# A change to a kernel

A Trainium2 kernel in raw Bass. Each change is traced through the code before it is run; then its result is given, and at the end why.

## The inputs

The reference program's inputs, by name, type and shape:

~~~text
x: float32 [32, 56, 56, 256]
L0_conv_dw_kernel: float32 [3, 3, 1, 256]
L0_conv_dw_bias: float32 [256]
L0_conv_pw_kernel: float32 [1, 1, 256, 256]
L0_conv_pw_bias: float32 [256]
L0_conv_gamma: float32 [256]
L0_conv_beta: float32 [256]
L0_conv_moving_mean: float32 [256]
L0_conv_moving_var: float32 [256]
L1_conv_w1: float32 [512, 512]
L1_conv_b1: float32 [512]
L1_conv_w2: float32 [512]
L1_conv_b2: float32 []
L1_conv_w_y: float32 [256]
~~~

## The kernel

This version passes the check below. Parts that the changes do not touch are left out, as marked.

~~~python
import numpy as np
from contextlib import ExitStack
import concourse.bass as bass
from concourse import mybir
B, H, W, C = 32, 56, 56, 256
HID = 512
P = 128
CK = C // P
NB = 16
HALVES = B // NB
WI = P // NB
T = W // WI
COLS = W * NB
PADX = 2
RROW = (W + 2 * PADX) * NB
# ... lines 16 to 30 stand in the diff
OUT_OF_RANGE = B * H * W
def ring_point(r, i):
    if i < 0 or i >= max(1, 8 * r):
        return None
# ... lines 35 to 43 left out
        for level in range(STAGE_LEVELS * s, STAGE_LEVELS * (s + 1)):
            seq += [(level, g) for g in range(GROUPS - 1 - s, -1, -1)]
    return seq
def shape_tables():
# ... lines 48 to 52 left out
    coef = np.zeros((P, TILES * WIN), np.float32)
    wrap = np.zeros((P, LEVELS // BODY_LEVELS), np.float32)
    img = np.arange(B)
    for c, (level, g) in enumerate(tile_sequence()):
        for q in range(Q):
            r = RINGS - Q + 1 - Q * g + q
            rows = slice(B * q, B * (q + 1))
# ... lines 60 to 63 left out
            t = level + 1
            at = ring_point(r, t) if r >= 1 and g < GROUPS else None
            if at is None:
                continue
            y, x = at
            near = [where[p] for p in ((y - 1, x), (y + 1, x), (y, x - 1), (y, x + 1)) if p in where]
            before = [p for p in near if p < (r, t)]
# ... lines 71 to 83 stand in the diff
        side[:, j] = 1.0 / np.where(wi == edge, inner - 1, inner)
# ... lines 85 to 93 stand in the diff
            return ctx.enter_context(nc.sbuf_tensor(name, shape, dt))
        def sem(name):
            return ctx.enter_context(nc.semaphore(name))
        x_tok = sb("x_tok", [P, X_SLOTS, T * C])
        relu_rows = sb("relu_rows", [P, R_SLOTS, CK, RROW])
        dw_rows = sb("dw_rows", [P, D_SLOTS, CK, DROW])
        nsum = sb("nsum", [P, N_SLOTS, CK, COLS])
        gn_out = sb("gn_out", [P, O_SLOTS, T, 2 * C])
        ident = sb("ident", [P, P])
# ... lines 103 to 110 stand in the diff
        b2_col = sb("b2_col", [P, 1])
        side_sb = sb("side_sb", [P, 4])
        bias_rows = sb("bias_rows", [P, C + HID], bf16)
# ... lines 114 to 124 stand in the diff
        assert TILES * WIN + GROUPS * HIST * 2 <= R_SLOTS * CK * RROW
        dd = dw_rows[:, :, :, :].rearrange("p a b c -> p (a b c)")
        row_sb = dd[0:1, 0:TILES * Q].bitcast(i32)
        oo = gn_out[:, :, :, :].rearrange("p a b c -> p (a b c)")
        def part(n, k, size):
            at = part.at
# ... lines 131 to 142 stand in the diff
        o = 9 * C
        w1b = su[:, o:o + CK * HID].rearrange("p (k n) -> p k n", k=CK); o += CK * HID
        pw_t = su[:, o:o + CK * C].rearrange("p (k n) -> p k n", k=CK); o += CK * C
        dwb_b = su[:, o:o + CK * P].rearrange("p (k n) -> p k n", k=CK); o += CK * P
        cst_b = su[:, o:o + CK * P].rearrange("p (k n) -> p k n", k=CK); o += CK * P
# ... lines 148 to 153 stand in the diff
        psum = ctx.enter_context(nc.psum_tensor("psum", [P, 8, 512], f32))
        x_ps = psum[:, 0:2, :].rearrange("p a n -> p (a n)")
        cv_ps = psum[:, 2:4, :]
        CH = COLS // 2
        x_in = [sem(f"x_in{i}") for i in range(X_SLOTS)]
        wts_in = sem("wts_in")
        setup_pe, setup_v, setup_a, setup_p = sem("setup_pe"), sem("setup_v"), sem("setup_a"), sem("setup_p")
        x_transposed = sem("x_transposed")
        row_ready = sem("row_ready")
        centre_ready = sem("centre_ready")
        centre_read = sem("centre_read")
        conv_step = sem("conv_step")
        dw_ready = sem("dw_ready")
        nsum_ready = sem("nsum_ready")
        gn_ready = sem("gn_ready")
        gn_copied = sem("gn_copied")
# ... lines 170 to 190 stand in the diff
        out_rows = out.rearrange("b h w c -> (b h w) c")
        N_W = 17
        def row_steps(eng, step):
            with eng.Fori(0, HALVES) as h:
                for k in range(UNROLL):
                    step(h, k, k)
                with eng.Fori(1, H // UNROLL) as j:
                    for k in range(UNROLL):
                        step(h, j * UNROLL + k, UNROLL + k)
                for k in range(H, LAST_STEP + 1):
                    step(h, k, k)
        def levels(eng, tile):
            c0 = 1
# ... lines 204 to 217 stand in the diff
            bc = lambda a, n: a.partition_broadcast(P)
            loads = [
                (gam, bc(gamma, C)), (bet, bc(beta, C)), (mme, bc(mmean, C)), (mva, bc(mvar, C)),
# ... lines 221 to 227 stand in the diff
            for dst, src in loads:
                sp.dma_start(dst, src).then_inc(wts_in, 16)
            for k in range(CK):
                sp.dma_start(taps[:, k, :], dwk.rearrange("a b o (k p) -> k p (a b o)", p=P)[k],
                             allow_slow_non_contiguous=True).then_inc(wts_in, 16)
            sp.dma_start(dwb_c, dwb.rearrange("(k p) -> p k", p=P),
                         allow_slow_non_contiguous=True).then_inc(wts_in, 16)
            sp.wait_ge(setup_pe, 7)
            def step(h, k, kk):
                if kk < H:
# ... lines 238 to 245 stand in the diff
                             ).then_inc(stored[zz % O_SLOTS], 16)
            with sp.Fori(0, HALVES) as h:
                for k in range(UNROLL):
                    step(h, k, k)
                with sp.Fori(1, H // UNROLL) as j:
                    for k in range(UNROLL):
                        step(h, j * UNROLL + k, UNROLL + k)
                for k in range(H, LAST_STEP + 3):
                    step(h, k, k)
            for i in range(O_SLOTS):
                sp.wait_ge(stored[i], 16 + 16 * HALVES * (H // O_SLOTS))
            sp.dma_start(row_sb, load_row).then_inc(tabs_in, 16)
# ... lines 258 to 275 stand in the diff
            pool.memset(relu_rows[:, :, :, :], 0.0)
            pool.memset(dw_rows[:, :, :, :], 0.0)
            pool.memset(s_col[:, :], 0.0).then_inc(setup_p, 1)
            pool.wait_ge(setup_p, 2)
            pool.affine_select(out=ident[:, :], in_=ident[:, :], compare_op=ALU.not_equal, fill=1.0,
                               base=0, pattern=[[-1, P]], channel_multiplier=1).then_inc(setup_p, 1)
            for i in range(O_SLOTS):
# ... lines 283 to 313 stand in the diff
                act.sem_inc(stored[i], 16)
# ... lines 315 to 380 stand in the diff
            def link(ins):
                done[0] += 1
                ins.then_inc(setup_v, 1)
                dve.wait_ge(setup_v, done[0])
            dve.wait_ge(wts_in, 16 * (N_W + 1))
            link(dve.tensor_scalar(t0, mva, EPS, None, ALU.add))
# ... lines 387 to 408 left out
            link(dve.tensor_tensor(cst, cst, psum[:, 0, 0:C], ALU.add))
            assert done[0] == SETUP_CST
            dve.wait_ge(setup_pe, 2)
            link(dve.tensor_copy(pw_t[:, 0, :], psum[:, 1, 0:C]))
            link(dve.tensor_copy(pw_t[:, 1, :], psum[:, 1, C:2 * C]))
            link(dve.tensor_copy(cst_b, psum[:, 2, 0:C].rearrange("p (k n) -> p k n", k=CK)))
# ... lines 415 to 422 stand in the diff
            link(dve.tensor_copy(brow[:, 0:C], cst))
            link(dve.tensor_tensor(brow[:, C:C + HID], b1_r, psum[:, 7, :], ALU.add))
            for i, p in enumerate((0, 32, 64)):
                link(dve.tensor_copy(bias_rows[p:p + 1, :], brow[p:p + 1, :]))
                if i < 2:
                    for p2 in (0, 32, 64)[i + 1:]:
                        link(dve.tensor_copy(bias_rows[p2:p2 + 1, :], brow[p2:p2 + 1, :]))
                        link(dve.tensor_tensor(brow2[p2:p2 + 1, :], brow[p2:p2 + 1, :],
                                               bias_rows[p2:p2 + 1, :], ALU.subtract))
                        link(dve.tensor_copy(brow[p2:p2 + 1, :], brow2[p2:p2 + 1, :]))
            assert done[0] == SETUP_V
            dve.sem_inc(dw_ready, 1)
# ... lines 435 to 488 stand in the diff
                    step(h, k, k)
                first = half_ops(UNROLL)
                body = half_ops(2 * UNROLL) - first
                with dve.Fori(1, H // UNROLL) as j:
                    ops["n"] = h * HALF_OPS + (first - body) + j * body
                    for k in range(UNROLL):
                        step(h, j * UNROLL + k, UNROLL + k)
                ops["n"] = h * HALF_OPS + half_ops(H)
                for k in range(H, LAST_STEP + 1):
# ... lines 498 to 560 stand in the diff
            for k in range(CK):
                last = pe.matmul(psum[:, 0, 0:C], dwb_b[:, k, :], pw[:, k, :], start=k == 0, stop=k == CK - 1)
            last.then_inc(setup_pe, 1)
            pe.wait_ge(setup_v, SETUP_CST)
            for k in range(CK):
                for m in range(CK):
                    pe.transpose(psum[:, 1, C * m + P * k:C * m + P * (k + 1)], pw[:, k, P * m:P * (m + 1)], ident[:, :])
            for k in range(CK):
                pe.transpose(psum[:, 2, P * k:P * (k + 1)], cst[:, P * k:P * (k + 1)], ident[:, :])
                last = pe.transpose(psum[:, 2, C + P * k:C + P * (k + 1)], wy_row[:, P * k:P * (k + 1)], ident[:, :])
            last.then_inc(setup_pe, 1)
            pe.wait_ge(setup_v, SETUP_T)
            for k in range(CK):
                for m in range(CK):
                    last = pe.matmul(psum[:, 4 + k, :], pw_t[:, m, P * k:P * (k + 1)], w1b[:, m, :],
                                     start=m == 0, stop=m == CK - 1)
            last.then_inc(setup_pe, 1)
            for bank, lhs in ((6, wy_b), (7, cst_b)):
                for m in range(CK):
                    last = pe.matmul(psum[:, bank, :], lhs[:, m, :], w1b[:, m, :], start=m == 0, stop=m == CK - 1)
                last.then_inc(setup_pe, 1)
            pe.wait_ge(setup_v, SETUP_V)
# ... lines 583 to 589 stand in the diff
                pe.wait_ge(row_ready, 1 + h * (2 * H) + 2 * k + c)
                for t in range(T):
                    last = pe.transpose(x_ps[:, P * t:P * (t + 1)],
                                        x_tok[:, kk % X_SLOTS, t * C + c * P:t * C + (c + 1) * P], ident[:, :])
                last.then_inc(x_transposed, 1)
            def centre_taps(h, y, yy, c):
                pe.wait_ge(row_ready, 1 + h * (2 * H) + 2 * y + 2)
                pe.wait_ge(centre_read, 1 + h * (2 * H) + 2 * y + c)
                for half in range(2):
                    for kx in range(3):
                        at = 2 * kx * NB + half * CH
                        last = pe.matmul(cv_ps[:, half, 0:CH], diag[:, c, kx, :],
                                         relu_rows[:, yy % R_SLOTS, c, at:at + CH], start=kx == 0, stop=kx == 2)
                last.then_inc(centre_ready, 1)
            def to_tokens(h, z, zz, i):
                if i == 0:
                    pe.wait_ge(nsum_ready, h * H + z + 1)
                pe.wait_ge(gn_copied, 1 + h * (4 * H) + (4 * z + i - 1 if zz or i else 0))
                for t in range(2 * i, min(2 * i + 2, T)):
                    bank = 4 + 2 * (i % 2) + t % 2
                    pe.matmul(psum[:, bank, 0:C], pick[:, :], bias_rows[:, 0:C], start=True, stop=False)
                    for c in range(CK):
                        pe.matmul(psum[:, bank, 0:C], dw_rows[:, zz % D_SLOTS, c, NB + P * t:NB + P * (t + 1)],
                                  pw[:, c, :], start=False, stop=c == CK - 1)
                    for c in range(CK):
                        last = pe.transpose(psum[:, bank, C + P * c:C + P * (c + 1)],
# ... lines 616 to 676 stand in the diff
           "L1_conv_w1", "L1_conv_b1", "L1_conv_w2", "L1_conv_b2", "L1_conv_w_y"]
def kernel(**inputs):
    import concourse.bacc as bacc
# ... lines 680 to 685 left out
    for n, a in named:
        arrays[n] = a
        aps.append(nc.dram_tensor(n, a.shape, mybir.dt.from_np(a.dtype), kind="ExternalInput").ap())
# ... lines 689 to 693 left out
~~~

## The check

Each version is built for the chip and then run in the instruction-level simulator with its race detector on. The run must end, and the outputs must be finite and agree with the reference within bounds. A version can fail by a data race, a semaphore race, a deadlock, NaN or inf, wrong values, a read of memory that it has not written, or a refusal by the build. The simulator fills memory that was never written with NaN and refuses most reads of bytes that still belong to an earlier tile.

## Change 1, to the kernel above

~~~diff
--- before.py
+++ after.py
@@ -16,15 +16,17 @@
 DROW = (W + 2) * NB
 R_SLOTS, D_SLOTS, X_SLOTS, N_SLOTS, O_SLOTS = 8, 4, 2, 2, 2
 UNROLL = 8
-LAST_STEP = H + 4
+LAST_STEP = H + 5
 EPS = 1e-3
 RINGS = H // 2
 Q = P // B
 GROUPS = RINGS // Q
 LEVELS = 8 * RINGS
 STAGE_LEVELS = LEVELS // GROUPS
-BODY_LEVELS = 4
+BODY_LEVELS = 8
+U_SLOTS, TILE_SLOTS, OUT_SLOTS, AHEAD = 4, 8, 4, 2
 TILES = 1 + sum(STAGE_LEVELS * (GROUPS - s) for s in range(GROUPS))
+WRAP_LEVEL = 6
 WIN = 13
 PAD = 7
 HIST = PAD + LEVELS + 1
@@ -71,13 +73,14 @@
             for r2, i2 in before:
                 if t == 8 * r - 1 and i2 == 0:
                     assert before.count((r, 0)) == 1 and before.count((r - 1, 0)) == 1
-                    assert level % BODY_LEVELS == 2 and g == GROUPS - 1 - level // STAGE_LEVELS
+                    assert level % BODY_LEVELS == WRAP_LEVEL and g == GROUPS - 1 - level // STAGE_LEVELS
                     wrap[rows, level // BODY_LEVELS] = 1.0 / len(near)
                     continue
                 d = t - i2
                 assert (r2 == r and d == 1) or (r2 == r - 1 and 1 <= d <= 7)
                 col = WIN - 2 if r2 == r else WIN - 1 - 2 * (d - 1)
-                coef[rows, c * WIN + col] = 1.0 / len(near)
+                n = GROUPS - level // STAGE_LEVELS
+                coef[rows, (c - n + 1 + 2 * g) * WIN + col] = 1.0 / len(near)
     side = np.zeros((P, 4), np.float32)
     wi = np.arange(P) // NB
     for j, (edge, inner) in enumerate(((0, 4), (WI - 1, 4), (0, 3), (WI - 1, 3))):
@@ -85,9 +88,11 @@
     return load_row, store_row, coef, wrap, side
 def build(nc, x, dwk, dwb, pwk, pwb, gamma, beta, mmean, mvar, w1, b1, w2, b2, wy,
           load_row, store_row, coef, wrap, side, scratch, out):
-    f32, bf16, i32 = mybir.dt.float32, mybir.dt.bfloat16, mybir.dt.int32
+    f32, f32r = mybir.dt.float32, mybir.dt.float32r
+    bf16, i32 = mybir.dt.bfloat16, mybir.dt.int32
     ALU = mybir.AluOpType
     ACT = mybir.ActivationFunctionType
+    AX = mybir.AxisListType
     ctx = ExitStack()
     with ctx:
         def sb(name, shape, dt=f32):
@@ -103,8 +108,10 @@
         pw = sb("pw", [P, CK, C])
         taps = sb("taps", [P, CK, 9])
         diag = sb("diag", [P, CK, 3, P])
-        w1_g = sb("w1_g", [P, CK, HID])
-        w1_n = sb("w1_n", [P, CK, HID])
+        w1_hi = sb("w1_hi", [P, 2 * CK, HID], f32r)
+        w1_lo = sb("w1_lo", [P, 2 * CK, HID], f32r)
+        u_hi = sb("u_hi", [P, U_SLOTS, 2 * C], f32r)
+        u_lo = sb("u_lo", [P, U_SLOTS, 2 * C], f32r)
         v_row = sb("v_row", [P, HID])
         w2_row = sb("w2_row", [P, HID])
         wy_row = sb("wy_row", [P, C])
@@ -114,11 +121,11 @@
         pick = sb("pick", [P, P], bf16)
         store_idx = sb("store_idx", [P, TILES], i32)
         s_col = sb("s_col", [P, GROUPS])
-        y_col = sb("y_col", [P, 2])
+        y_lvl = sb("y_lvl", [P, 2, GROUPS])
         wrap_tmp = sb("wrap_tmp", [P, 1])
-        win_tmp = sb("win_tmp", [P, WIN])
+        win_tmp = sb("win_tmp", [P, GROUPS, WIN])
         wrap_sb = sb("wrap_sb", [P, LEVELS // BODY_LEVELS])
-        idx_col = sb("idx_col", [P, 4], i32)
+        idx_col = sb("idx_col", [P, OUT_SLOTS], i32)
         rr = relu_rows[:, :, :, :].rearrange("p a b c -> p (a b c)")
         coef_sb = rr[:, 0:TILES * WIN]
         hist = rr[:, TILES * WIN:TILES * WIN + GROUPS * HIST * 2].rearrange("p (g n) -> p g n", g=GROUPS)
@@ -131,12 +138,11 @@
             part.at += k * size
             return oo[:, at:at + k * size].rearrange("p (k n) -> p k n", k=k)
         part.at = 0
-        x_tile = part("x_tile", 4, 2 * C)
-        u_t = part("u_t", 2, 2 * C)
+        x_tile = part("x_tile", TILE_SLOTS, 2 * C)
         pre_s = part("pre_s", 2, HID)
         th = part("th", 2, HID)
-        o_tile = part("o_tile", 4, C)
-        prod = part("prod", 1, HID)
+        o_tile = part("o_tile", OUT_SLOTS, C)
+        prod = x_tok[:, 0, 0:HID]
         assert part.at <= O_SLOTS * T * 2 * C
         su = gn_out[:, :, :, :].rearrange("p a b c -> p (a b c)")
         gam, bet, mme, mva, pwb_r, inv, cst, t0, t1 = (su[:, C * i:C * (i + 1)] for i in range(9))
@@ -148,6 +154,7 @@
         wy_b = su[:, o:o + CK * P].rearrange("p (k n) -> p k n", k=CK); o += CK * P
         b1_r = su[:, o:o + HID]; o += HID
         dwb_c = su[:, o:o + CK]; o += CK
+        w1a = su[:, o:o + CK * HID].rearrange("p (k n) -> p k n", k=CK); o += CK * HID
         brow = x_tok[:, 0, 0:C + HID]
         brow2 = x_tok[:, 0, C + HID:2 * (C + HID)]
         assert o <= O_SLOTS * T * 2 * C
@@ -170,21 +177,23 @@
         stored = [sem(f"stored{i}") for i in range(O_SLOTS)]
         tabs_in = sem("tabs_in")
         hist_zero = sem("hist_zero")
-        tile_in = [sem(f"tile_in{i}") for i in range(4)]
+        tile_in = [sem(f"tile_in{i}") for i in range(TILE_SLOTS)]
         u_ready = sem("u_ready")
-        ut_ready = sem("ut_ready")
+        hi_ready = sem("hi_ready")
+        lo_ready = sem("lo_ready")
         pre_ready = sem("pre_ready")
         pres_ready = sem("pres_ready")
         th_ready = sem("th_ready")
         y_ready = sem("y_ready")
         hist_ready = sem("hist_ready")
+        win_ready = sem("win_ready")
         s_ready = sem("s_ready")
         wrap_step = sem("wrap_step")
         out_ready = sem("out_ready")
         idx_ready = sem("idx_ready")
         out_stored = sem("out_stored")
         pool_gate = sem("pool_gate")
-        tile_out = [sem(f"tile_out{i}") for i in range(4)]
+        tile_out = [sem(f"tile_out{i}") for i in range(OUT_SLOTS)]
         x_v = x.rearrange("b h (w t) c -> h b w (t c)", t=T)
         sc_rows = scratch.rearrange("h w b t n -> (h w b t) n")
         sc_v = scratch.rearrange("h w (b a) t n -> h (w b) a (t n)", a=HALVES)
@@ -204,14 +213,20 @@
             for s in range(GROUPS):
                 n = GROUPS - s
                 iters = STAGE_LEVELS // BODY_LEVELS
-                with eng.Fori(0, iters) as it:
+                def body(it):
                     for l in range(BODY_LEVELS):
                         for j in range(n):
-                            k = l * n + j
-                            tile(c0 + k + it * (BODY_LEVELS * n), c0 + k,
-                                 (c0 + k) // 4 + it * n, s * STAGE_LEVELS + it * BODY_LEVELS + l,
-                                 n, j, l, s * iters + it)
+                            cc = c0 + l * n + j
+                            tile(cc + it * (BODY_LEVELS * n), cc, it,
+                                 s * STAGE_LEVELS + it * BODY_LEVELS + l, n, j, l, s * iters + it)
+                last_stage = s == GROUPS - 1
+                with eng.Fori(0, iters - last_stage) as it:
+                    body(it)
+                if last_stage:
+                    body(iters - 1)
                 c0 += STAGE_LEVELS * n
+        def times(cc, it, n, slots):
+            return cc // slots + it * (BODY_LEVELS * n // slots)
         block = ctx.enter_context(nc.Block())
         @block.sync
         def _(sp):
@@ -221,7 +236,7 @@
                 (pwb_r, bc(pwb, C)), (wy_row[:, :], bc(wy, C)), (w2_row[:, :], bc(w2, HID)),
                 (b1_r, bc(b1, HID)), (b2_col[:, :], bc(b2, 1)),
                 (pw[:, :, :], pwk.rearrange("a b (k p) n -> p (a b k) n", p=P)),
-                (w1_g[:, :, :], w1[0:C, :].rearrange("(k p) n -> p k n", p=P)),
+                (w1a, w1[0:C, :].rearrange("(k p) n -> p k n", p=P)),
                 (w1b, w1[C:2 * C, :].rearrange("(k p) n -> p k n", p=P)),
                 (side_sb[:, :], side), (store_idx[:, :], store_row), (wrap_sb[:, :], wrap),
             ]
@@ -238,8 +253,8 @@
                     sp.wait_ge(x_transposed, 1 + h * (2 * H) + (2 * k - 2 if kk >= 2 else 0))
                     sp.dma_start(x_tok[:, kk % X_SLOTS, :],
                                  x_v[k, bass.ds(h, NB, HALVES), :, :]).then_inc(x_in[kk % X_SLOTS], 16)
-                if kk >= 7:
-                    store(h, k - 7, kk - 7)
+                if kk >= 8:
+                    store(h, k - 8, kk - 8)
             def store(h, z, zz):
                 sp.wait_ge(gn_copied, 1 + h * (4 * H) + 4 * z + 4)
                 sp.dma_start(sc_v[z, :, h, :], gn_out[:, zz % O_SLOTS, :, :].rearrange("p t n -> p (t n)")
@@ -258,18 +273,18 @@
             sp.dma_start(coef_sb, coef).then_inc(tabs_in, 16)
             sp.wait_ge(tabs_in, 32)
             regs = [sp.alloc_register(f"row{q}") for q in range(Q)]
-            def load(c, cc, per_slot, *_):
+            def load(c, cc, *_):
                 sp.load(regs, row_sb[0:1, bass.ds(c * Q, Q)])
                 sp.wait_ge(out_ready, c + 1)
                 for q in range(Q):
                     row = sp.snap(regs[q], min_val=0, max_val=(H * WI - 1) * B * T + T - 1)
-                    sp.dma_start(x_tile[B * q:B * (q + 1), cc % 4, :],
-                                 sc_rows[bass.ds(row, B, T), :]).then_inc(tile_in[cc % 4], 16)
-            load(0, 0, 0)
+                    sp.dma_start(x_tile[B * q:B * (q + 1), cc % TILE_SLOTS, :],
+                                 sc_rows[bass.ds(row, B, T), :]).then_inc(tile_in[cc % TILE_SLOTS], 16)
+            load(0, 0)
             levels(sp, load)
         @block.gpsimd
         def _(pool):
-            pool.sem_inc(out_stored, 4)
+            pool.sem_inc(out_stored, OUT_SLOTS)
             pool.memset(ident[:, :], 0.0).then_inc(setup_p, 1)
             pool.memset(pick[:, :], 0.0)
             pool.memset(bias_rows[:, :], 0.0)
@@ -283,31 +298,30 @@
                 pool.wait_ge(stored[i], 16 + 16 * HALVES * (H // O_SLOTS))
             pool.memset(hist, 0.0).then_inc(hist_zero, 1)
             pool.wait_ge(wts_in, 16 * (N_W + 1))
-            def store(c, cc, per_slot, *_):
+            def store(c, cc, it, level, n, *_):
+                slot = cc % OUT_SLOTS
                 pool.wait_ge(out_stored, c + 1)
                 pool.sem_inc(pool_gate, 1)
-                pool.tensor_copy(idx_col[:, cc % 4:cc % 4 + 1], store_idx[:, bass.ds(c, 1)]).then_inc(idx_ready, 1)
+                pool.tensor_copy(idx_col[:, slot:slot + 1], store_idx[:, bass.ds(c, 1)]).then_inc(idx_ready, 1)
                 pool.wait_ge(idx_ready, c + 1)
                 pool.sem_inc(pool_gate, 1)
-                pool.wait_ge(out_ready, 4 + c + 1)
+                pool.wait_ge(out_ready, TILE_SLOTS + c + 1)
                 pool.sem_inc(pool_gate, 1)
-                pool.indirect_dma_start(out_rows, bass.IndirectOffsetOnAxis(idx_col[:, cc % 4:cc % 4 + 1], 0),
-                                        o_tile[:, cc % 4, :], None, bounds_check=OUT_OF_RANGE - 1,
-                                        oob_is_err=False).then_inc(tile_out[cc % 4], 16)
+                pool.indirect_dma_start(out_rows, bass.IndirectOffsetOnAxis(idx_col[:, slot:slot + 1], 0),
+                                        o_tile[:, slot, :], None, bounds_check=OUT_OF_RANGE - 1,
+                                        oob_is_err=False).then_inc(tile_out[slot], 16)
                 if cc:
-                    before = per_slot if cc % 4 else per_slot - 1
-                    pool.wait_ge(tile_out[(cc - 1) % 4], 16 * (before + 1))
+                    pool.wait_ge(tile_out[(cc - 1) % OUT_SLOTS], 16 * (times(cc - 1, it, n, OUT_SLOTS) + 1))
                     pool.sem_inc(out_stored, 1)
-            store(0, 0, 0)
+            store(0, 0, 0, 0, 0)
             levels(pool, store)
-            for i in range(4):
-                pool.wait_ge(tile_out[i], 16 * len(range(i, TILES, 4)))
+            for i in range(OUT_SLOTS):
+                pool.wait_ge(tile_out[i], 16 * len(range(i, TILES, OUT_SLOTS)))
         @block.scalar
         def _(act):
             act.wait_ge(setup_v, 1)
             act.activation(t1, t0, ACT.Sqrt).then_inc(setup_a, 1)
             act.sem_inc(row_ready, 1)
-            act.sem_inc(ut_ready, 2)
             act.sem_inc(th_ready, 2)
             act.sem_inc(gn_copied, 1)
             for i in range(O_SLOTS):
@@ -315,66 +329,58 @@
             act.wait_ge(setup_p, 3)
             act.wait_ge(setup_pe, 7)
             act.wait_ge(setup_v, SETUP_V)
+            def relu(h, k, kk, c):
+                act.wait_ge(x_transposed, 1 + h * (2 * H) + 2 * k + c + 1)
+                if c == 0:
+                    act.wait_ge(dw_ready, 1 + h * H + (k - 5 if kk >= 6 else 0))
+                act.activation(relu_rows[:, kk % R_SLOTS, c, PADX * NB:PADX * NB + COLS].rearrange(
+                                   "p (w t b) -> p t b w", t=T, b=NB),
+                               x_ps[:, 0:COLS].rearrange("p (t b w) -> p t b w", b=NB, w=WI),
+                               ACT.Relu).then_inc(row_ready, 1)
+            def copy_out(h, z, zz, i):
+                edge = zz in (0, H - 1)
+                tiles = range(2 * i, min(2 * i + 2, T))
+                act.wait_ge(gn_ready, 1 + h * (4 * H) + 4 * z + i + 1)
+                if i == 0:
+                    act.wait_ge(stored[zz % O_SLOTS], 16 + h * (8 * H) + 8 * (z - zz % 2))
+                bank = 4 + 2 * (i % 2)
+                act.activation(gn_out[:, zz % O_SLOTS, tiles[0]:tiles[-1] + 1, 0:C],
+                               psum[:, bank:bank + len(tiles), 0:C], ACT.Copy)
+                inner = [t for t in tiles if t not in (0, T - 1)]
+                for t in tiles:
+                    if t in (0, T - 1):
+                        col = (2 if edge else 0) + (t == T - 1)
+                        last = act.activation(gn_out[:, zz % O_SLOTS, t, C:2 * C],
+                                              psum[:, bank + t % 2, C:2 * C], ACT.Copy,
+                                              scale=side_sb[:, col:col + 1])
+                if inner:
+                    b0 = bank + inner[0] % 2
+                    last = act.activation(gn_out[:, zz % O_SLOTS, inner[0]:inner[-1] + 1, C:2 * C],
+                                          psum[:, b0:b0 + len(inner), C:2 * C], ACT.Copy,
+                                          scale=1.0 / (3 if edge else 4))
+                last.then_inc(gn_copied, 1)
             def step(h, k, kk):
-                if kk < H:
-                    for c in range(CK):
-                        act.wait_ge(x_transposed, 1 + h * (2 * H) + 2 * k + c + 1)
-                        if c == 0:
-                            act.wait_ge(dw_ready, 1 + h * H + (k - 5 if kk >= 6 else 0))
-                        act.activation(relu_rows[:, kk % R_SLOTS, c, PADX * NB:PADX * NB + COLS].rearrange(
-                                           "p (w t b) -> p t b w", t=T, b=NB),
-                                       x_ps[:, 0:COLS].rearrange("p (t b w) -> p t b w", b=NB, w=WI),
-                                       ACT.Relu).then_inc(row_ready, 1)
-                z, zz = k - 5, kk - 5
-                if 0 <= zz < H:
-                    edge = zz in (0, H - 1)
-                    for i in range(4):
-                        tiles = range(2 * i, min(2 * i + 2, T))
-                        act.wait_ge(gn_ready, 1 + h * (4 * H) + 4 * z + i + 1)
-                        if i == 0:
-                            act.wait_ge(stored[zz % O_SLOTS], 16 + h * (8 * H) + 8 * (z - zz % 2))
-                        bank = 4 + 2 * (i % 2)
-                        act.activation(gn_out[:, zz % O_SLOTS, tiles[0]:tiles[-1] + 1, 0:C],
-                                       psum[:, bank:bank + len(tiles), 0:C], ACT.Copy)
-                        inner = [t for t in tiles if t not in (0, T - 1)]
-                        for t in tiles:
-                            if t in (0, T - 1):
-                                col = (2 if edge else 0) + (t == T - 1)
-                                last = act.activation(gn_out[:, zz % O_SLOTS, t, C:2 * C],
-                                                      psum[:, bank + t % 2, C:2 * C], ACT.Copy,
-                                                      scale=side_sb[:, col:col + 1])
-                        if inner:
-                            b0 = bank + inner[0] % 2
-                            last = act.activation(gn_out[:, zz % O_SLOTS, inner[0]:inner[-1] + 1, C:2 * C],
-                                                  psum[:, b0:b0 + len(inner), C:2 * C], ACT.Copy,
-                                                  scale=1.0 / (3 if edge else 4))
-                        last.then_inc(gn_copied, 1)
+                for c in range(CK):
+                    if kk < H:
+                        relu(h, k, kk, c)
+                    if 0 <= kk - 6 < H:
+                        copy_out(h, k - 6, kk - 6, 2 * c)
+                        copy_out(h, k - 6, kk - 6, 2 * c + 1)
             row_steps(act, step)
-            def copy_u(c, cc):
+            def high_part(c, cc):
                 act.wait_ge(u_ready, c + 1)
                 act.wait_ge(pre_ready, c + 1)
-                act.activation(u_t[:, cc % 2, :], psum[:, cc % 2, :], ACT.Copy).then_inc(ut_ready, 1)
-            def tile(c, cc, *_, ahead=2):
-                if ahead:
-                    copy_u(c + ahead, cc + ahead)
+                act.activation(u_hi[:, cc % U_SLOTS, :], psum[:, cc % 4, :], ACT.Copy).then_inc(hi_ready, 1)
+            def tile(c, cc, *_):
+                if not isinstance(c, int) or c + AHEAD < TILES:
+                    high_part(c + AHEAD, cc + AHEAD)
                 act.wait_ge(pres_ready, 4 + c + 1)
                 act.wait_ge(y_ready, c + 1)
                 act.activation(th[:, cc % 2, :], pre_s[:, cc % 2, :], ACT.Tanh).then_inc(th_ready, 1)
-            copy_u(0, 0)
-            copy_u(1, 1)
+            for c in range(AHEAD):
+                high_part(c, c)
             tile(0, 0)
-            c0 = 1
-            for s in range(GROUPS):
-                n = GROUPS - s
-                per, iters = BODY_LEVELS * n, STAGE_LEVELS // BODY_LEVELS
-                last_stage = s == GROUPS - 1
-                with act.Fori(0, iters - last_stage) as it:
-                    for k in range(per):
-                        tile(c0 + k + it * per, c0 + k)
-                if last_stage:
-                    for k in range(TILES - per, TILES):
-                        tile(k, k, ahead=2 if k + 2 < TILES else 0)
-                c0 += STAGE_LEVELS * n
+            levels(act, tile)
         @block.vector
         def _(dve):
             done = [0]
@@ -415,8 +421,10 @@
             link(dve.tensor_copy(wy_b, psum[:, 2, C:2 * C].rearrange("p (k n) -> p k n", k=CK)))
             assert done[0] == SETUP_T
             dve.wait_ge(setup_pe, 3)
-            for k in range(CK):
-                link(dve.tensor_copy(w1_n[:, k, :], psum[:, 4 + k, :]))
+            for k in range(2 * CK):
+                w = w1a[:, k, :] if k < CK else psum[:, 2 + k, :]
+                link(dve.tensor_copy(w1_hi[:, k, :], w))
+                link(dve.tensor_tensor(w1_lo[:, k, :], w, w1_hi[:, k, :].bitcast(f32), ALU.subtract))
             dve.wait_ge(setup_pe, 4)
             link(dve.tensor_copy(v_row[:, :], psum[:, 6, :]))
             dve.wait_ge(setup_pe, 5)
@@ -435,54 +443,74 @@
             dve.sem_inc(centre_read, 1)
             dve.sem_inc(pres_ready, 4)
             dve.sem_inc(y_ready, 2)
-            dve.sem_inc(s_ready, GROUPS)
-            dve.sem_inc(out_ready, 4)
+            dve.sem_inc(s_ready, 1)
+            dve.sem_inc(lo_ready, 4)
+            dve.sem_inc(out_ready, TILE_SLOTS)
             ops = {"n": 0}
             HALF_OPS = half_ops()
             def chain(ins):
                 ops["n"] = ops["n"] + 1
                 ins.then_inc(conv_step, 1)
                 return ops["n"]
+            def conv_chain(h, y, yy, c):
+                dst = dw_rows[:, yy % D_SLOTS, c, NB:NB + COLS]
+                steps = []
+                for ky in (0, 2):
+                    if not 0 <= yy + 2 * (ky - 1) < H:
+                        continue
+                    for kx in range(3):
+                        src = relu_rows[:, (yy + 2 * (ky - 1)) % R_SLOTS, c, 2 * kx * NB:2 * kx * NB + COLS]
+                        w = taps[:, c, 3 * ky + kx:3 * ky + kx + 1]
+                        steps.append((src, w))
+                def one(i, src, w):
+                    if i == 0:
+                        dve.wait_ge(centre_ready, h * (2 * H) + 2 * y + c + 1)
+                        return dve.scalar_tensor_tensor(
+                            out=dst.rearrange("p (a n) -> p a n", a=2),
+                            in0=src.rearrange("p (a n) -> p a n", a=2), scalar=w,
+                            in1=cv_ps[:, :, 0:CH], op0=ALU.mult, op1=ALU.add)
+                    return dve.scalar_tensor_tensor(out=dst, in0=src, scalar=w, in1=dst, op0=ALU.mult, op1=ALU.add)
+                for i, (src, w) in enumerate(steps):
+                    n = chain(one(i, src, w))
+                    yield
+                    dve.wait_ge(conv_step, n)
+                    if i == 0:
+                        dve.sem_inc(centre_read, 1)
+            def sum_chain(h, z, zz):
+                dst = nsum[:, zz % N_SLOTS, :, :]
+                dve.wait_ge(gn_ready, 1 + h * (4 * H) + (4 * (z - 1) if zz >= 2 else 0))
+                mid = dw_rows[:, zz % D_SLOTS, :, :]
+                n = chain(dve.tensor_tensor(dst, mid[:, :, 0:COLS], mid[:, :, 2 * NB:2 * NB + COLS], ALU.add))
+                for dz in (-1, 1):
+                    if 0 <= zz + dz < H:
+                        yield
+                        dve.wait_ge(conv_step, n)
+                        n = chain(dve.tensor_tensor(dst, dst, dw_rows[:, (zz + dz) % D_SLOTS, :, NB:NB + COLS], ALU.add))
+                yield
+                dve.wait_ge(conv_step, n)
+                dve.sem_inc(nsum_ready, 1)
             def step(h, k, kk):
-                y, yy = k - 3, kk - 3
+                y, yy, z, zz = k - 3, kk - 3, k - 5, kk - 5
+                first, second = [], []
                 if 0 <= yy < H:
-                    kys = [ky for ky in (0, 2) if 0 <= yy + 2 * (ky - 1) < H]
-                    for c in range(CK):
-                        dst = dw_rows[:, yy % D_SLOTS, c, NB:NB + COLS]
-                        def src(ky, kx):
-                            r = (yy + 2 * (ky - 1)) % R_SLOTS
-                            return relu_rows[:, r, c, 2 * kx * NB:2 * kx * NB + COLS]
-                        rows = [(ky, kx) for ky in kys for kx in range(3)]
-                        for i, (ky, kx) in enumerate(rows):
-                            w = taps[:, c, 3 * ky + kx:3 * ky + kx + 1]
-                            if i == 0:
-                                dve.wait_ge(centre_ready, h * (2 * H) + 2 * y + c + 1)
-                                if c == 0:
-                                    dve.wait_ge(row_ready, 1 + h * (2 * H) + (2 * y + 6 if yy + 2 < H else 2 * H))
-                                    dve.wait_ge(gn_ready, 1 + h * (4 * H) + (4 * (y - 3) if yy >= 4 else 0))
-                                n = chain(dve.scalar_tensor_tensor(
-                                    out=dst.rearrange("p (a n) -> p a n", a=2),
-                                    in0=src(ky, kx).rearrange("p (a n) -> p a n", a=2), scalar=w,
-                                    in1=cv_ps[:, :, 0:CH], op0=ALU.mult, op1=ALU.add))
-                                dve.wait_ge(conv_step, n)
-                                dve.sem_inc(centre_read, 1)
-                            else:
-                                n = chain(dve.scalar_tensor_tensor(out=dst, in0=src(ky, kx), scalar=w, in1=dst,
-                                                                   op0=ALU.mult, op1=ALU.add))
-                                dve.wait_ge(conv_step, n)
+                    dve.wait_ge(row_ready, 1 + h * (2 * H) + (2 * y + 6 if yy + 2 < H else 2 * H))
+                    dve.wait_ge(gn_ready, 1 + h * (4 * H) + (4 * (y - 3) if yy >= 4 else 0))
+                    first.append(conv_chain(h, y, yy, 0))
+                if 0 <= zz < H:
+                    second.append(sum_chain(h, z, zz))
+                elif first:
+                    next(first[0])
+                if 0 <= yy < H:
+                    second.append(conv_chain(h, y, yy, 1))
+                while first or second:
+                    for queue in (first, second):
+                        while queue:
+                            if next(queue[0], queue) is queue:
+                                queue.pop(0)
+                                continue
+                            break
+                if 0 <= yy < H:
                     dve.sem_inc(dw_ready, 1)
-                z, zz = k - 4, kk - 4
-                if 0 <= zz < H:
-                    dst = nsum[:, zz % N_SLOTS, :, :]
-                    dve.wait_ge(gn_ready, 1 + h * (4 * H) + (4 * (z - 1) if zz >= 2 else 0))
-                    mid = dw_rows[:, zz % D_SLOTS, :, :]
-                    last = dve.tensor_tensor(dst, mid[:, :, 0:COLS], mid[:, :, 2 * NB:2 * NB + COLS], ALU.add)
-                    for dz in (-1, 1):
-                        if 0 <= zz + dz < H:
-                            dve.wait_ge(conv_step, chain(last))
-                            last = dve.tensor_tensor(dst, dst, dw_rows[:, (zz + dz) % D_SLOTS, :, NB:NB + COLS], ALU.add)
-                    dve.wait_ge(conv_step, chain(last))
-                    dve.sem_inc(nsum_ready, 1)
             with dve.Fori(0, HALVES) as h:
                 ops["n"] = h * HALF_OPS
                 for k in range(UNROLL):
@@ -498,63 +526,81 @@
                     step(h, k, k)
             dve.wait_ge(tabs_in, 32)
             dve.wait_ge(hist_zero, 1)
-            def add_s(c, cc, n, j):
-                dve.wait_ge(pre_ready, 2 + c + 1)
+            def low_part(c, cc):
+                dve.wait_ge(hi_ready, c + 1)
+                slot = cc % U_SLOTS
+                dve.tensor_tensor(u_lo[:, slot, :], psum[:, cc % 4, :], u_hi[:, slot, :].bitcast(f32),
+                                  ALU.subtract).then_inc(lo_ready, 1)
+            def add_s(c, cc, level, g):
+                dve.wait_ge(pre_ready, 4 + c + 1)
                 dve.wait_ge(th_ready, c + 1)
-                dve.wait_ge(s_ready, GROUPS + c - n)
-                g = n - 1 - j
+                dve.wait_ge(s_ready, level + 1)
                 dve.scalar_tensor_tensor(out=pre_s[:, cc % 2, :], in0=v_row[:, :], scalar=s_col[:, g:g + 1],
                                          in1=psum[:, 4 + cc % 4, :], op0=ALU.mult,
                                          op1=ALU.add).then_inc(pres_ready, 1)
-            def finish(c, cc, per_slot, level, n, j, l, body):
-                g = n - 1 - j if n else GROUPS
-                y = y_col[:, cc % 2:cc % 2 + 1]
+            def dot(c, cc, y):
                 dve.wait_ge(th_ready, 2 + c + 1)
-                dve.tensor_tensor_reduce(out=prod[:, 0, :], in0=th[:, cc % 2, :], in1=w2_row[:, :], scale=1.0,
+                dve.tensor_tensor_reduce(out=prod, in0=th[:, cc % 2, :], in1=w2_row[:, :], scale=1.0,
                                          scalar=b2_col[:, 0:1], op0=ALU.mult, op1=ALU.add,
                                          accum_out=y).then_inc(y_ready, 1)
+            def finish(c, cc, y):
+                dve.wait_ge(y_ready, 2 + c + 1)
+                dve.wait_ge(out_stored, c + 1)
+                dve.scalar_tensor_tensor(out=o_tile[:, cc % OUT_SLOTS, :], in0=wy_row[:, :], scalar=y,
+                                         in1=x_tile[:, cc % TILE_SLOTS, 0:C], op0=ALU.mult,
+                                         op1=ALU.add).then_inc(out_ready, 1)
+            def next_s(c, level, n, l, body, ys):
                 dve.wait_ge(y_ready, 2 + c + 1)
                 own = (level + PAD) * 2
-                inner = own + 1
-                if n:
-                    dve.tensor_copy(hist[:, g, bass.ds(own, 1)], y)
-                    for q in range(1, Q):
-                        last = dve.tensor_copy(hist[B * q:B * (q + 1), g, bass.ds(inner, 1)],
-                                               y_col[B * (q - 1):B * q, cc % 2:cc % 2 + 1])
-                if g > 0:
-                    last = dve.tensor_copy(hist[0:B, g - 1, bass.ds(inner, 1)],
-                                           y_col[B * (Q - 1):P, cc % 2:cc % 2 + 1])
+                dve.tensor_copy(hist[:, 0:n, bass.ds(own, 1)], ys[:, 0:n].rearrange("p (g o) -> p g o", o=1))
+                for q in range(Q):
+                    src = ys[B * ((q - 1) % Q):B * ((q - 1) % Q + 1), (q == 0):n]
+                    if q or n > 1:
+                        last = dve.tensor_copy(hist[B * q:B * (q + 1), 0:n - (q == 0), bass.ds(own + 1, 1)],
+                                               src.rearrange("p (g o) -> p g o", o=1))
                 last.then_inc(hist_ready, 1)
-                if n:
-                    dve.wait_ge(hist_ready, c + 1)
-                    dve.scalar_tensor_tensor(out=win_tmp[:, :], in0=hist[:, g, bass.ds(level * 2 + 3, WIN)],
-                                             scalar=1.0, in1=coef_sb[:, bass.ds(c * WIN, WIN)], op0=ALU.mult,
-                                             op1=ALU.mult, accum_out=s_col[:, g:g + 1]).then_inc(s_ready, 1)
-                    if l == 2 and j == 0:
-                        dve.wait_ge(s_ready, GROUPS + c)
-                        dve.tensor_tensor(wrap_tmp[:, :], hist[:, g, 2 * PAD:2 * PAD + 1],
-                                          hist[:, g, 2 * PAD + 1:2 * PAD + 2], ALU.add).then_inc(wrap_step, 1)
-                        dve.wait_ge(wrap_step, 2 * body + 1)
-                        dve.scalar_tensor_tensor(out=s_col[:, g:g + 1], in0=wrap_tmp[:, :],
-                                                 scalar=wrap_sb[:, bass.ds(body, 1)], in1=s_col[:, g:g + 1],
-                                                 op0=ALU.mult, op1=ALU.add).then_inc(wrap_step, 1)
-                        dve.wait_ge(wrap_step, 2 * body + 2)
-                dve.wait_ge(out_stored, c + 1)
-                dve.scalar_tensor_tensor(out=o_tile[:, cc % 4, :], in0=wy_row[:, :], scalar=y,
-                                         in1=x_tile[:, cc % 4, 0:C], op0=ALU.mult,
-                                         op1=ALU.add).then_inc(out_ready, 1)
-            add_s(0, 0, 1, 0)
-            finish(0, 0, 0, 0, 0, 0, 0, 0)
-            waiting = []
-            def tile(*a):
-                c, cc, per_slot, level, n, j, l, body = a
-                add_s(c, cc, n, j)
+                dve.wait_ge(hist_ready, level + 2)
+                first = c - (n - 1)
+                dve.tensor_tensor(win_tmp[:, 0:n, :], hist[:, 0:n, bass.ds(level * 2 + 3, WIN)],
+                                  coef_sb[:, bass.ds(first * WIN, n * WIN)].rearrange("p (g w) -> p g w", g=n),
+                                  ALU.mult).then_inc(win_ready, 1)
+                dve.wait_ge(win_ready, level + 1)
+                dve.tensor_reduce(s_col[:, 0:n], win_tmp[:, 0:n, :], axis=AX.X, op=ALU.add).then_inc(s_ready, 1)
+                if l == WRAP_LEVEL:
+                    g = n - 1
+                    dve.tensor_tensor(wrap_tmp[:, :], hist[:, g, 2 * PAD:2 * PAD + 1],
+                                      hist[:, g, 2 * PAD + 1:2 * PAD + 2], ALU.add).then_inc(wrap_step, 1)
+                    dve.wait_ge(s_ready, level + 2)
+                    dve.wait_ge(wrap_step, 2 * body + 1)
+                    dve.scalar_tensor_tensor(out=s_col[:, g:g + 1], in0=wrap_tmp[:, :],
+                                             scalar=wrap_sb[:, bass.ds(body, 1)], in1=s_col[:, g:g + 1],
+                                             op0=ALU.mult, op1=ALU.add).then_inc(wrap_step, 1)
+                    dve.wait_ge(wrap_step, 2 * body + 2)
+            def y_of(level, g):
+                return y_lvl[:, level % 2, g:g + 1]
+            for c in range(AHEAD):
+                low_part(c, c)
+            centre_y = y_of(1, 0)
+            add_s(0, 0, 0, 0)
+            low_part(AHEAD, AHEAD)
+            dot(0, 0, centre_y)
+            dve.wait_ge(y_ready, 2 + 1)
+            dve.tensor_copy(hist[0:B, GROUPS - 1, 2 * PAD + 1:2 * PAD + 2],
+                            y_lvl[B * (Q - 1):P, 1, 0:1]).then_inc(hist_ready, 1)
+            before = [centre_y]
+            def tile(c, cc, it, level, n, j, l, body):
+                g = n - 1 - j
+                add_s(c, cc, level, g)
+                if not isinstance(c, int) or c + AHEAD < TILES:
+                    low_part(c + AHEAD, cc + AHEAD)
                 if j:
-                    finish(*waiting.pop())
-                waiting.append(a)
+                    dot(c - 1, cc - 1, y_of(l, g + 1))
+                finish(c - 1, cc - 1, y_of(l, g + 1) if j else y_of(l - 1, 0))
                 if j == n - 1:
-                    finish(*waiting.pop())
+                    dot(c, cc, y_of(l, 0))
+                    next_s(c, level, n, l, body, y_lvl[:, l % 2, 0:GROUPS])
             levels(dve, tile)
+            finish(TILES - 1, TILES - 1, y_of(BODY_LEVELS - 1, 0))
         @block.tensor
         def _(pe):
             pe.wait_ge(setup_v, SETUP_DIAG)
@@ -583,7 +629,7 @@
             pe.sem_inc(setup_pe, 2)
             pe.sem_inc(x_transposed, 1)
             pe.sem_inc(gn_ready, 1)
-            pe.sem_inc(pre_ready, 2)
+            pe.sem_inc(pre_ready, 4)
             def transpose_row(h, k, kk, c):
                 if c == 0:
                     pe.wait_ge(x_in[kk % X_SLOTS], h * (8 * H) + 8 * (k - kk % 2) + 16)
@@ -616,61 +662,56 @@
                                             nsum[:, zz % N_SLOTS, c, P * t:P * (t + 1)], ident[:, :])
                 last.then_inc(gn_ready, 1)
             def step(h, k, kk):
-                y, yy, z, zz = k - 3, kk - 3, k - 5, kk - 5
+                y, yy, z, zz = k - 3, kk - 3, k - 6, kk - 6
                 for c in range(CK):
-                    if 0 <= yy < H:
-                        centre_taps(h, y, yy, c)
+                    if 0 <= yy < H and c == 0:
+                        centre_taps(h, y, yy, 0)
                     if kk < H:
                         transpose_row(h, k, kk, c)
+                    if 0 <= yy < H and c == 0:
+                        centre_taps(h, y, yy, 1)
                     if 0 <= zz < H:
                         to_tokens(h, z, zz, 2 * c)
                         to_tokens(h, z, zz, 2 * c + 1)
             row_steps(pe, step)
-            def transpose_tile(c, cc, per_slot):
-                pe.wait_ge(tile_in[cc % 4], 16 * Q * (per_slot + 1))
-                pe.wait_ge(ut_ready, c + 1)
+            def transpose_tile(c, cc, it, n):
+                slot = cc % TILE_SLOTS
+                pe.wait_ge(tile_in[slot], 16 * Q * (times(cc, it, n, TILE_SLOTS) + 1))
+                pe.wait_ge(lo_ready, c + 1)
                 for k in range(4):
-                    last = pe.transpose(psum[:, cc % 2, P * k:P * (k + 1)], x_tile[:, cc % 4, P * k:P * (k + 1)], ident[:, :])
+                    last = pe.transpose(psum[:, cc % 4, P * k:P * (k + 1)], x_tile[:, slot, P * k:P * (k + 1)], ident[:, :])
                 last.then_inc(u_ready, 1)
             def hidden(c, cc):
-                pe.wait_ge(ut_ready, 2 + c + 1)
+                pe.wait_ge(lo_ready, 4 + c + 1)
                 pe.wait_ge(pres_ready, c + 1)
                 bank = psum[:, 4 + cc % 4, :]
                 pe.matmul(bank, pick[:, :], bias_rows[:, C:C + HID], start=True, stop=False)
-                for k in range(4):
-                    w = (w1_g if k < CK else w1_n)[:, k % CK, :]
-                    last = pe.matmul(bank, u_t[:, cc % 2, P * k:P * (k + 1)], w, start=False, stop=k == 3)
+                for k in range(2 * CK):
+                    hi = u_hi[:, cc % U_SLOTS, P * k:P * (k + 1)]
+                    lo = u_lo[:, cc % U_SLOTS, P * k:P * (k + 1)]
+                    pe.matmul(bank, hi, w1_hi[:, k, :], start=False, stop=False)
+                    pe.matmul(bank, hi, w1_lo[:, k, :], start=False, stop=False)
+                    last = pe.matmul(bank, lo, w1_hi[:, k, :], start=False, stop=k == 2 * CK - 1)
                 last.then_inc(pre_ready, 1)
-            transpose_tile(0, 0, 0)
-            transpose_tile(1, 1, 0)
-            hidden(0, 0)
-            c0 = 1
-            for s in range(GROUPS):
-                n = GROUPS - s
-                per, iters = BODY_LEVELS * n, STAGE_LEVELS // BODY_LEVELS
-                last_stage = s == GROUPS - 1
-                with pe.Fori(0, iters - last_stage) as it:
-                    for k in range(per):
-                        cc = c0 + k
-                        transpose_tile(cc + 1 + it * per, cc + 1, (cc + 1) // 4 + it * n)
-                        hidden(cc + it * per, cc)
-                if last_stage:
-                    for cc in range(TILES - per, TILES):
-                        if cc + 1 < TILES:
-                            transpose_tile(cc + 1, cc + 1, (cc + 1) // 4)
-                        hidden(cc, cc)
-                c0 += STAGE_LEVELS * n
+            def tile(c, cc, it, level, n, *_):
+                if not isinstance(c, int) or c + AHEAD < TILES:
+                    transpose_tile(c + AHEAD, cc + AHEAD, it, n)
+                hidden(c, cc)
+            for c in range(AHEAD):
+                transpose_tile(c, c, 0, 0)
+            tile(0, 0, 0, 0, 0)
+            levels(pe, tile)
 SETUP_DIAG = 1 + 6 + CK + 3 + 1 + CK + 3
 SETUP_CST = SETUP_DIAG + 3 * CK + 1
 SETUP_T = SETUP_CST + 4
-SETUP_V = SETUP_T + CK + 1 + 2 + (1 + 6) + (1 + 3) + 1
+SETUP_V = SETUP_T + 4 * CK + 1 + 2 + (1 + 6) + (1 + 3) + 1
 def half_ops(steps=LAST_STEP + 1):
     n = 0
     for k in range(steps):
         if 0 <= k - 3 < H:
             n += CK * 3 * sum(0 <= k - 3 + d < H for d in (-2, 2))
-        if 0 <= k - 4 < H:
-            n += 1 + sum(0 <= k - 4 + d < H for d in (-1, 1))
+        if 0 <= k - 5 < H:
+            n += 1 + sum(0 <= k - 5 + d < H for d in (-1, 1))
     return n
 _INPUTS = ["x", "L0_conv_dw_kernel", "L0_conv_dw_bias", "L0_conv_pw_kernel", "L0_conv_pw_bias",
            "L0_conv_gamma", "L0_conv_beta", "L0_conv_moving_mean", "L0_conv_moving_var",
~~~

### Trace

1. Hunks, in order.
 - Constants: `LAST_STEP = H + 5`, `BODY_LEVELS = 8`, `U_SLOTS, TILE_SLOTS, OUT_SLOTS, AHEAD = 4, 8, 4, 2`, `WRAP_LEVEL = 6`.
 - Tables: wrap assertion; `coef` stored by group within a level.
 - Buffers: `w1_hi/lo`, `u_hi/lo` in f32r; `y_lvl`, wider `win_tmp`; eight `x_tile` slots; `prod` moved to `x_tok`; `w1a` in `gn_out`.
 - Semaphores: `ut_ready` replaced by `hi_ready`, `lo_ready`; `win_ready` added.
 - `levels`: eight levels per body, last body peeled; `times`.
 - sync and gpsimd: store at `k - 8`, new slot counts.
 - scalar: relu and copy-out alternate; `high_part`.
 - vector: weight split, conv and sum generators, `low_part`, `dot`, `finish`, `next_s`.
 - tensor: reordered conv step, banks 0-3 for tiles, three f32r products per block; `SETUP_V`, `half_ops`.

2. Space. `x_tile` 4096, `pre_s` 1024, `th` 1024, `o_tile` 1024 give 7168 words, equal to `O_SLOTS * T * 2 * C` = 2·7·512. Set-up: 2304+1024+512+768+512+2+1024 = 6146, below 7168. SBUF bytes: the five big row buffers 61440+29696+14336+28672+14336 = 148480; new f32r buffers 32768; `ident`, `pw`, `taps`, `diag` 5704; rows 5120; bf16 1792; `store_idx` 897·4 = 3588; small columns below 2 KiB. That is about 198000 of about 212800, so more than 5 KiB remain. `coef_sb` plus `hist` is 11661+3248 = 14909, below 15360.

3. Set-up count. The loop over `2 * CK` makes two links each, so 8, which is `4 * CK` in `SETUP_V`. For k=2,3 the source `psum[:, 2 + k, :]` is banks 4 and 5, written before `setup_pe` 3. `w1a` takes the place of `w1_g` in the load list, so `N_W` stays. Act overwrites `gn_out` only after `setup_v` reaches SETUP_V. Closed.

4. Conv generators. Could DVE block on `centre_ready` for c=1 while PE waits for `centre_read`? At k=3, zz=-2, so `next(first[0])` issues op 0 of c=0; the loop resumes it, waits `conv_step`, increments `centre_read`, and only then issues c=1. At k=5 the sum's first op stands between, and c=0 resumes before c=1 heads its queue. PE calls `centre_taps(h, y, yy, 1)` before `to_tokens`. No cycle here.
 `conv_step` waits now have a later op in flight, for instance wait n with n+1 issued. The Trainium skill (PSUM) states that the VectorE queue is strict FIFO, and one engine makes all the increments, so count n means op n has finished.

5. Slots in conv, middle step k=20. DVE writes dw row 17 (slot 1, earlier row 13). It waits `gn_ready` 1+4·14, so rows 0-13 are finished in PE. The sum of z=15 reads rows 14-16, slots 2, 3, 0. PE tokens z=14 read slot 2. Disjoint. `nsum` slot 15%2 was last read by z=13, and the wait 4·(z-1)=56 covers rows 0-13. PE needs `nsum_ready` for 14, from DVE step 19.
 Act relu 20 overwrites row 12; its `dw_ready` wait covers dw rows up to 14, the last reader of relu row 12. Act copies z=14 only after store 12, which sync issues in its step 20; load 20 ahead of it needs only rows up to 18 transposed.

6. Conv ends. Tail k=56..61 gives PE and act z=50..55; sync's tail reaches 63, so z=55. DVE's z=55 is at k=60. `half_ops` uses k-5, matching. Body trips contain 8·(12+3)=120 ops, uniform since kk=8..15 gives y=5..12, z=3..10. `h` restarts at HALF_OPS. Closed.

7. Level loop. TILES = 897. Each body advances 8n, divisible by 8, 4 and 2, so static `cc` picks the right slots. `times(cc+2, it, n, 8)` is (cc+2)//8 + it·n, exact also into the next stage. The peeled body has integer c; c+2<897 stops at 894, identically in PE, act and DVE.

8. Ahead pipeline, tile c.
 - PE transposes c+2 on `lo_ready` c+3, that is (start 4) low(c-2): bank (c+2)%4 is free.
 - Act's high(c+2) waits `pre_ready` c+3, that is hidden(c-2): `u_hi` slot free; DVE's low(c+2) follows `hi_ready`, so `u_lo` is free as well.
 - hidden(c) waits low(c), issued in DVE tile c-2, and `pres_ready` c+1, so bank 4+c%4 was read by add_s(c-4).
 - add_s(c) waits hidden(c) and tanh(c-2); tanh(c) waits add_s(c) and dot(c-2).

 First trip: low(0), low(1), add_s(0) after hidden(0), low(2) after high(2), which act issues before tanh(0); PE transposed tile 2 before hidden(0). No cycle. Could early `lo_ready` let PE enter banks 0-3 during conv? Its `tile_in` wait follows sync's waits on all `stored`, so conv reads are over.

9. f32r operands. Both sides of each of the three products are f32r, written by tensor_copy, activation or tensor_tensor with f32r outputs before their semaphores. `low_part` has one PSUM and one SBUF input, legal on VectorE. One bank, 512 fp32 columns, `start` once, `stop` on the last. hi·hi + hi·lo + lo·hi drops only lo·lo.

10. Table positions. Tile c of group g sits at first+(n-1-g); `c - n + 1 + 2 * g` gives first+g, which `next_s` reads by g. Wrap level 8r-2 is 6 mod 8, and `level // 8` equals body s·4+it.

11. History. Level L writes columns 2L+14 and 2L+15; the window is 2L+3..2L+15. Quarter q≥1 takes quarter q-1 for 0:n; q=0 takes quarter 3 of groups 1:n into 0:n-1, as the old per-tile copies did. The centre writes column 15 of group 6, the old inner column at level 0. `hist_ready`: centre 1, level L waits L+2. `win_ready` L+1. `s_ready` starts at 1; level L waits L+1. With the wrap, `wrap_step` 2·body+2 is awaited before the next add_s. `s_col` is overwritten after dot(c), whose tanh followed every add_s of that level.

12. y parity and output. Level parity equals l parity; `y_of(l - 1, 0)` at l=0 gives slot 1, matching l=7 and the centre's `y_of(1, 0)`. For j>0, tile c-1 is group g+1. `prod` writes are separated, since `finish` waits `y_ready` between dot(c-1) and dot(c). `finish(c)` waits `out_stored` c+1, which store(c-3) supplies after `tile_out` of c-4. Sync's load c waits finish(c-8). The last finish(896) uses slot 1, and store 896 waits `out_ready` 8+897, which it supplies. Is `prod` in `x_tok` safe? DVE waited `tabs_in`, which follows every conv store.

13. Weighing. No fault was found in space, slots, counts, order or tables. The riskiest new access is the PE write to bank (c+2)%4 two tiles ahead, closed by `pe.wait_ge(lo_ready, c + 1)` against the start value 4. What remains is builder treatment of f32r. The forecast is a pass.

Verdict before the run: it passes the check (chance of passing: 87 in 100).

### Result

The version passed the check.

## Why change 1 passed

A near version deadlocked:

~~~text
DeadlockException: Deadlock detected!
simulate(): machine quiescent with 31 timeline(s) still parked — deadlock:
  Core 0: PE waits for DVE, DVE waits for PE.
  The program has branches, so an instruction said to be still to come may never run.
  Core 0: PE is stuck at I-24670 (Matmult, kernel.py:645): centre_read (Sem110) is 1 and must be >= 2. DVE I-16715 (EventSemaphore, just before kernel.py:472) would add 1, but comes 2 instructions after I-16709, where DVE is stuck; 31 more instructions 
~~~

From that version to this one:

~~~diff
--- before.py
+++ after.py
@@ -122,5 +122,5 @@
         store_idx = sb("store_idx", [P, TILES], i32)
         s_col = sb("s_col", [P, GROUPS])
-        y_lvl = sb("y_lvl", [P, 2, GROUPS + 1])
+        y_lvl = sb("y_lvl", [P, 2, GROUPS])
         wrap_tmp = sb("wrap_tmp", [P, 1])
         win_tmp = sb("win_tmp", [P, GROUPS, WIN])
@@ -499,4 +499,6 @@
                 if 0 <= zz < H:
                     second.append(sum_chain(h, z, zz))
+                elif first:
+                    next(first[0])
                 if 0 <= yy < H:
                     second.append(conv_chain(h, y, yy, 1))
@@ -579,5 +581,5 @@
             for c in range(AHEAD):
                 low_part(c, c)
-            centre_y = y_of(1, GROUPS)
+            centre_y = y_of(1, 0)
             add_s(0, 0, 0, 0)
             low_part(AHEAD, AHEAD)
@@ -585,5 +587,5 @@
             dve.wait_ge(y_ready, 2 + 1)
             dve.tensor_copy(hist[0:B, GROUPS - 1, 2 * PAD + 1:2 * PAD + 2],
-                            y_lvl[B * (Q - 1):P, 1, GROUPS:GROUPS + 1]).then_inc(hist_ready, 1)
+                            y_lvl[B * (Q - 1):P, 1, 0:1]).then_inc(hist_ready, 1)
             before = [centre_y]
             def tile(c, cc, it, level, n, j, l, body):
~~~

The easiest place to break is the mutual wait of PE and DVE around `cv_ps` on the first convolution rows. `centre_taps` for c=1 waits `centre_read` at 1 + 2y + 1. DVE supplies that only when the c=0 `conv_chain` is resumed after its first `yield`: `dve.wait_ge(conv_step, n)`, then `dve.sem_inc(centre_read, 1)`. The c=1 chain's first action is to wait `centre_ready`, which PE gives after those taps.

At k=3 and k=4, `zz` is negative, so no sum chain heads `second`. The added `elif first:` with `next(first[0])` issues c=0's first op before the loop. The loop's first turn then resumes c=0 and increments `centre_read` before c=1 is reached. From k=5 the sum chain fills that place.

Without the line, the first turn at k=3 issues c=0's op and goes straight to c=1's wait. The message fits with y=0: `centre_read` is 1 and must be at least 2, and the DVE increment lies 2 instructions beyond where DVE is stuck. The message does not print the DVE instruction, but it says that DVE waits for PE, and in the printed order the wait on PE that stands before that increment is c=1's `centre_ready` wait. The deciding rule comes from the code: an engine cannot reach an increment placed behind a wait that depends on it.

On a chip. No chip run of this version is shown, and a pass in the simulator leaves that open.

The trace in hindsight. The forecast was right. Step 4 decided it: it raised the `centre_ready`/`centre_read` question, ran k=3 and k=5, and closed it with `next(first[0])`, the very line the near version lacks. Its k=3 case covers k=4 too, where `zz` is -1. The pass settles for the simulator and build the one doubt that step 13 left, f32r handling, and agrees with its closing of the PE write to bank (c+2)%4 two tiles ahead. Step 13 ranked that bank write as riskiest, though the near run broke at step 4's place.

To carry over. When generators interleave two dependency chains on one engine, trace the first trips where a filler chain is absent, and check that the increment the other engine needs is issued before the wait that needs that engine's answer.
